# A change to a kernel

A Trainium2 kernel in Tile. Each change is traced through the code before it is run; then its result is given, and at the end why.

## The inputs

The reference program's inputs, by name, type and shape:

~~~text
x: float32 [4, 1024, 512]
cond_1024: float32 [4, 512]
mask_BxS_bf1: bool [4, 1024]
L0_cond_torus_dist: float32 [1, 1024, 1024]
L0_cond_ln1_g: float32 [512]
L0_cond_ln1_b: float32 [512]
L0_cond_Wqkv: float32 [512, 1536]
L0_cond_Wout: float32 [512, 512]
L0_cond_torus_scale: float32 [16]
L0_cond_ln2_g: float32 [512]
L0_cond_ln2_b: float32 [512]
L0_cond_W1: float32 [512, 2048]
L0_cond_b1: float32 [2048]
L0_cond_W2: float32 [2048, 512]
L0_cond_b2: float32 [512]
L0_cond_Wt: float32 [512, 1024]
L0_cond_bt: float32 [1024]
L1_cond_g1: float32 [512]
L1_cond_w_ada1: float32 [1024, 512]
L1_cond_b_ada1: float32 [1024]
L1_cond_w_qkv: float32 [1536, 512]
L1_cond_b_qkv: float32 [1536]
L1_cond_w_proj: float32 [512, 512]
L1_cond_b_proj: float32 [512]
L1_cond_g2: float32 [512]
L1_cond_w_ada2: float32 [1024, 512]
L1_cond_b_ada2: float32 [1024]
L1_cond_w_fc1: float32 [2048, 512]
L1_cond_b_fc1: float32 [2048]
L1_cond_w_fc2: float32 [512, 2048]
L1_cond_b_fc2: float32 [512]
~~~

## The kernel

This version passes the check below. Parts that the changes do not touch are left out, as marked.

~~~python
from contextlib import ExitStack
import concourse.bass as bass
import concourse.tile as tile
from concourse import mybir
from concourse._compat import with_exitstack
from concourse.masks import make_identity
F32 = mybir.dt.float32
BF16 = mybir.dt.bfloat16
U8 = mybir.dt.uint8
AF = mybir.ActivationFunctionType
ALU = mybir.AluOpType
AX = mybir.AxisListType
PSUM = bass.MemoryType.PSUM
DRAM = bass.MemoryType.DRAM
P = 128
B, L, D, H, F = 4, 1024, 512, 16, 2048
HD = D // H
KT = D // P
FT = F // P
LT = L // P
NT = B * LT
NHG = D // P
HPG = H // NHG
QC = 256
NQ = QC // P
EPS = 1e-5
RMS_EPS = 1e-6
FMAX = 3.0e38
BIG = 1e30
MAGIC = 12582912.0
SCALE = float(HD) ** -0.5
ALL = {
# ... lines 33 to 35 left out
def two_blocks(ctx: ExitStack, tc: tile.TileContext, a: dict, out: bass.AP):
    nc = tc.nc
    const = ctx.enter_context(tc.tile_pool(name="const", bufs=1))
    dram = ctx.enter_context(tc.tile_pool(name="dram", bufs=1, space=DRAM))
    def column(name, n):
        t = const.tile([P, n], F32, name=f"col_{name}")
        nc.scalar.dma_start(t, a[name].rearrange("(t p) -> p t", p=P))
        return t
    def row(pool, name, parts=P):
        v = a[name]
        t = pool.tile([parts, v.shape[0]], F32, name=f"row_{name}")
        nc.scalar.dma_start(t, v.partition_broadcast(parts))
        return t
    ident = const.tile([P, P], F32, name="ident")
    make_identity(nc, ident)
    identb = const.tile([P, P], BF16, name="identb")
    nc.vector.tensor_copy(identb, ident)
    ones = const.tile([P, P], F32, name="ones")
    nc.gpsimd.memset(ones, 1.0)
    onesb = const.tile([P, P], BF16, name="onesb")
    nc.gpsimd.memset(onesb, 1.0)
    eps_ln = const.tile([P, 1], F32, name="eps_ln")
    nc.gpsimd.memset(eps_ln, EPS)
    eps_rms = const.tile([P, 1], F32, name="eps_rms")
    nc.gpsimd.memset(eps_rms, RMS_EPS)
    g1c, b1c = column("L0_cond_ln1_g", KT), column("L0_cond_ln1_b", KT)
    g2c, b2c = column("L0_cond_ln2_g", KT), column("L0_cond_ln2_b", KT)
    btc = column("L0_cond_bt", 2 * KT)
    bf1c = column("L0_cond_b1", FT)
    tscale = row(const, "L0_cond_torus_scale")
    mod_a = const.tile([P, KT, B], F32, name="mod_a")
    mod_b = const.tile([P, KT, B], F32, name="mod_b")
    ada_rows = {
        n: [dram.tile([2, D], F32, name=f"ada{n}_{b}") for b in range(B)] for n in (1, 2)
    }
    squares = const.tile([P, NT], F32, name="squares")
    wf1 = dram.tile([P, KT, F], BF16, name="wf1_q")
    wf2 = dram.tile([P, FT, D], BF16, name="wf2_q")
    x1, x2, x3 = (
        [dram.tile([P, D], F32, name=f"x{n}_{t}") for t in range(NT)] for n in (1, 2, 3)
    )
    def copy(i, o, x):
        if i % 2:
            nc.vector.tensor_copy(o, x)
        else:
            nc.scalar.copy(o, x)
    def norm_stats(small, xs):
        n = len(xs)
        mv = small.tile([P, n, 2], F32, name="mv")
        for i, x in enumerate(xs):
            st = small.tile([P, 6], F32, name="bnst")
            nc.vector.bn_stats(st, x)
            nc.vector.bn_aggr(mv[:, i, :], st)
        rstd = small.tile([P, n], F32, name="rstd")
        nc.scalar.activation(rstd, mv[:, :, 1], AF.Sqrt, bias=eps_ln)
        nc.vector.reciprocal(rstd, rstd)
        return mv, rstd
    def quantise(small, src, dst, wmean, deq):
        am = small.tile([src.shape[0], 1], F32, name="am")
        nc.vector.tensor_reduce(am, src, AX.X, ALU.max, apply_absolute_value=True)
        s = factors(small, am, wmean, deq)
        nc.vector.tensor_scalar(src, src, s, MAGIC, ALU.mult, ALU.add)
        nc.gpsimd.tensor_scalar(dst, src, 1.0, -MAGIC, ALU.mult, ALU.add)
    def factors(small, am, wmean, deq):
        n = am.shape[0]
        nc.vector.tensor_scalar(am, am, EPS, 1.0 / 127.0, ALU.max, ALU.mult)
        s = small.tile([n, 1], F32, name="qs")
        nc.vector.reciprocal(s, am)
        nc.vector.tensor_scalar_mul(deq, am, wmean[:n])
        return s
    def ternary(stage, small, psum, mean, src, dst):
        shape = list(src[0].shape)
        size = shape[1] * shape[2]
        def load(view):
            w = stage.tile([P, F], F32, name="wpiece")[:, :size]
            nc.sync.dma_start(w.rearrange("p (m n) -> p m n", m=shape[1]), view)
            return w
        part = small.tile([P, len(src)], F32, name="part", tag="part")
# ... lines 114 to 122 left out
        tot = psum.tile([P, len(src)], F32, name="tot", tag="mm")
# ... lines 124 to 126 left out
        s = small.tile([P, 1], F32, name="ws", tag="ws")
        nc.vector.reciprocal(s, mean)
        w = load(src[0])
        for t in range(len(src)):
# ... lines 131 to 134 left out
            if isinstance(dst[t], tuple):
                q = stage.tile([P, F], BF16, name="wpiece_q", bufs=1)[:, :size]
# ... lines 137 to 144 left out
    def attention(pools, parts, softmax, clean, masked, pieces, early):
        small, pts, ots, op, ps_s, ps_mm, ps_acc = pools
        begin, half, exp = softmax
        stats, prep, qkv, project = parts
        heads, sums, pt, es, lows, o_tiles, mask, accs = {}, {}, {}, {}, {}, {}, {}, {}
        def start(u, j):
            es[u, j] = begin(u[0], u[1], u[2] * NQ + u[3], j)
        def scores(u, c):
            b, hg, qc, qi = u
            qt = qc * NQ + qi
            if c == 0:
                if qi == 0:
                    sums[b, hg, qc] = small.tile([P, NQ, HPG], F32, name="sums")
                lows[u] = small.tile([P, HPG, 2], F32, name="low")
            qT, kT, _ = heads[b, hg]
            s = [ps_s.tile([P, 512], F32, name="scores", tag="s") for _ in range(HPG)]
# ... lines 161 to 175 left out
        def weigh(u, j):
            exp(es[u, j], lows[u][:, j, 1:2], sums[u[:3]][:, u[3], j : j + 1])
        def turn(u, j, h2, engine):
            b, hg, qc, qi = u
            if qi == 0:
                pt[b, hg, qc, j, h2] = pts.tile([P, LT // 2, QC], F32, name="pt", tag=f"pt{h2}")
            tr = ps_mm.tile([P, LT // 2, P], F32, name="tr", tag="mm")
            for k in range(LT // 2):
                nc.tensor.transpose(
                    tr[:, k, :], es[u, j][:, bass.ts(h2 * (LT // 2) + k, P)], ident
                )
            engine(pt[b, hg, qc, j, h2][:, :, bass.ts(qi, P)], tr)
        def product(pair, k):
            b, hg, qc = pair
            if k == 0:
                accs[pair] = ps_acc.tile([P, 2, QC], F32, name="acc", tag="acc")
            acc, v = accs[pair][:, 0, :], heads[b, hg][2]
            for j in range(HPG):
                nc.tensor.matmul(
                    acc[j * HD : (j + 1) * HD, :],
                    lhsT=v[:, k, j * HD : (j + 1) * HD],
                    rhs=pt[b, hg, qc, j, k // (LT // 2)][:, k % (LT // 2), :],
                    start=(k == 0), stop=(k == LT - 1),
                )
        def take(pair):
            o_t = ots.tile([P, QC], F32, name="o_t")
            clean(o_t, accs[pair][:, 0, :])
            r = sums.pop(pair)
            nc.vector.reciprocal(r, r)
            nc.vector.tensor_scalar_max(r, r, 0.0)
            return pair, o_t, r
        def back(pair, o_t, r):
            b, hg, qc = pair
            tr = accs.pop(pair)[:, 1, :].rearrange("p (n q) -> p n q", n=NQ)
            for q in range(NQ):
                nc.tensor.transpose(tr[:, q, :], o_t[:, bass.ts(q, P)], ident)
            for q in range(NQ):
                if hg == 0:
                    o_tiles[b, qc * NQ + q] = op.tile([P, D], F32, name="o")
                nc.vector.tensor_tensor(
                    o_tiles[b, qc * NQ + q][:, bass.ts(hg, P)].rearrange(
                        "p (j d) -> p j d", j=HPG
                    ),
                    tr[:, q, :].rearrange("p (j d) -> p j d", j=HPG),
                    r[:, q, :].unsqueeze(2).to_broadcast([P, HPG, HD]),
                    ALU.mult,
                )
        units = [
# ... lines 224 to 230 left out
        SL = 8
        n_stats, n_prep, n_qkv, n_proj = pieces
        plan = {}
        def spread(gen, n, first, last):
            slots = [s for s in range(first, last) if s % SL > 5 or (s % 4 and s // SL % 2 == 0)]
            for p in range(n):
                plan.setdefault(slots[p * len(slots) // n], []).append((gen, 1))
            plan.setdefault(last - 1, []).append((gen, 1000))
        def in_turn(*gens):
            gens = list(gens)
            while gens:
                gen = gens.pop(0)
                for free in gen:
                    yield free
                    if free:
                        gens.append(gen)
                        break
        for b in range(B):
            first = b * NHG * nu
            if b:
                at = first - nu
                spread(stats(b), n_stats, SL * (at - 2 * nu), SL * (at - nu if early else at))
                spread(prep(b), n_prep, SL * (at - nu if early else at), SL * (at + 4))
                spread(qkv(b, 0, heads), n_qkv, SL * (at + 4), SL * first)
            for hg in range(1, NHG):
                at = first + (hg - 1) * nu
                gen = qkv(b, hg, heads)
                if b and hg == 1:
                    both = in_turn(project(b - 1, o_tiles), gen)
                    spread(both, n_proj + n_qkv, SL * (at + 2) + 2, SL * (at + nu))
                else:
                    spread(gen, n_qkv, SL * (at + 1), SL * (at + nu))
        end = len(units)
        spread(project(B - 1, o_tiles), n_proj, SL * (end + 2) + 2, SL * (end + nu))
        for gen in (stats(0), prep(0), qkv(0, 0, heads)):
            for _ in gen:
                pass
        mask[0] = masked(0)
        for j in range(HPG):
            start(units[0], j)
        ready = None
        with tc.manual_schedule(engines=ALL):
            for i in range(end + nu):
                now = units[i] if i < end else None
                old = units[i - 1] if 0 < i <= end else None
                pair = units[i - 3][:3] if i % 2 and 3 <= i < end + 3 else None
                for c in range(2):
                    if now:
                        scores(now, c)
                    if c:
                        groups = (2, 0), (3, 0), (2, 1), (3, 1)
                        exps = [(now, 0), (now, 1)] if now else []
                        steps = (), (4, 5, 6, 7), (), ()
                    else:
                        groups = (0, 0), (0, 1), (1, 0), (1, 1)
                        exps = [(old, 2), (old, 3)] if old else []
                        steps = (), (0, 1, 2, 3), (), ()
                    for k in range(4):
# ... lines 289 to 301 left out
                        elif ready and k == 0:
                            back(*ready)
                            ready = None
                        for gen, n in plan.get(SL * i + 4 * c + k, ()):
                            for _ in range(n):
                                if next(gen, None) is None:
                                    break
                    if i + 1 < end:
                        after = units[i + 1]
                        if c == 0 and after[0] not in mask:
                            mask[after[0]] = masked(after[0])
                        for j in (0, 1) if c == 0 else (2, 3):
                            start(after, j)
    def exponentials(e, low, total):
        nc.scalar.activation(e, e, AF.Exp, bias=low, scale=-1.0, accum_out=total)
    with ExitStack() as st:
        wp = st.enter_context(tc.tile_pool(name="l0w", bufs=1))
        wqkv = wp.tile([P, KT, 3 * D], F32, name="wqkv")
        wout = wp.tile([P, KT, D], F32, name="wout")
        xp = st.enter_context(tc.tile_pool(name="l0x", bufs=5))
        def load_x(b, t):
            x = xp.tile([P, D], F32, name="x_in")
            nc.sync.dma_start(x, a["x"][b, bass.ts(t, P), :])
            return x
        with tc.tile_pool(name="mod", bufs=1) as ap, tc.tile_pool(
            name="mod_ps", bufs=1, space=PSUM
        ) as ps:
            gT = ap.tile([P, KT, B], F32, name="gT")
            nc.sync.dma_start(gT, a["condT"].rearrange("(t p) b -> p t b", p=P))
            wt = ap.tile([P, KT, 2 * D], F32, name="wt")
            nc.sync.dma_start(wt, a["L0_cond_Wt"].rearrange("(t p) n -> p t n", p=P))
            nc.scalar.activation(gT, gT, AF.Gelu_apprx_tanh)
            tp_ps = ps.tile([P, 2 * KT, B], F32, name="tp_ps", tag="mm")
            for m in range(2 * KT):
                for k in range(KT):
                    nc.tensor.matmul(
                        tp_ps[:, m, :],
                        lhsT=wt[:, k, bass.ts(m, P)],
                        rhs=gT[:, k, :],
                        start=(k == 0),
                        stop=(k == KT - 1),
                    )
            tp = ap.tile([P, 2 * KT, B], F32, name="tp")
            nc.vector.tensor_tensor(
                tp, tp_ps, btc.unsqueeze(2).to_broadcast([P, 2 * KT, B]), ALU.add
            )
            for o, v in ((mod_a, g1c), (mod_b, b1c)):
                nc.vector.scalar_tensor_tensor(
                    o, tp[:, :KT, :], 1.0, v.unsqueeze(2).to_broadcast([P, KT, B]),
                    ALU.add, ALU.mult,
                )
            nc.vector.tensor_tensor(mod_b, mod_b, tp[:, KT:, :], ALU.add)
        for k in range(KT):
            nc.sync.dma_start(wqkv[:, k, :], a["L0_cond_Wqkv"][bass.ts(k, P), :])
        nc.sync.dma_start(wout, a["L0_cond_Wout"].rearrange("(t p) n -> p t n", p=P))
        tmp = st.enter_context(tc.tile_pool(name="l0t", bufs=2))
        hp = st.enter_context(tc.tile_pool(name="l0h", bufs=1))
        qkvp = st.enter_context(tc.tile_pool(name="l0qkv", bufs=2))
        dp = st.enter_context(tc.tile_pool(name="l0d", bufs=2))
        sp = st.enter_context(tc.tile_pool(name="l0s", bufs=9))
        pts = st.enter_context(tc.tile_pool(name="l0pt", bufs=6))
        op = st.enter_context(tc.tile_pool(name="l0o", bufs=LT))
        small = st.enter_context(tc.tile_pool(name="l0small", bufs=4))
        ps_s = st.enter_context(tc.tile_pool(name="l0ps_s", bufs=4, space=PSUM))
        ps_mm = st.enter_context(tc.tile_pool(name="l0ps_mm", bufs=3, space=PSUM))
        ps_acc = st.enter_context(tc.tile_pool(name="l0ps_acc", bufs=1, space=PSUM))
        hT, rows = {}, {}
        def masked(b):
            m8 = tmp.tile([P, L], U8, name="m8", bufs=1)
            nc.sync.dma_start(m8, a["mask"][b].partition_broadcast(P))
            m = tmp.tile([P, L], BF16, name="maskb")
            nc.gpsimd.tensor_scalar(m, m8, -BIG, BIG, ALU.mult, ALU.add)
            return m
        def stats(b):
            mv = small.tile([P, LT, 2], F32, name="mv")
            for t in range(LT):
                st = small.tile([P, 6], F32, name="bnst")
                nc.vector.bn_stats(st, load_x(b, t))
                nc.vector.bn_aggr(mv[:, t, :], st)
                yield True
            rstd = small.tile([P, LT], F32, name="rstd")
            nc.scalar.activation(rstd, mv[:, :, 1], AF.Sqrt, bias=eps_ln)
            nc.vector.reciprocal(rstd, rstd)
            rows[b] = mv, rstd
            yield True
        def prep(b):
            mv, rstd = rows.pop(b)
            hT[b] = hp.tile([P, KT, L], F32, name="hT")
            xs = []
            for t in range(LT):
                x = load_x(b, t)
                nc.vector.tensor_scalar(
                    x, x, mv[:, t, 0:1], rstd[:, t : t + 1], ALU.subtract, ALU.mult
                )
                xs.append(x)
                yield True
                if t % 4 < 3:
                    continue
                yield True
                yield True
                for k in range(KT):
                    tr = ps_mm.tile([P, 4, P], F32, name="tr_x", tag="mm")
                    for i in range(4):
                        nc.tensor.transpose(tr[:, i, :], xs[i][:, bass.ts(k, P)], ident)
                    nc.scalar.activation(
                        hT[b][:, k, bass.ts(t // 4, 512)],
                        tr.rearrange("p t q -> p (t q)"),
                        AF.Identity,
                        scale=mod_a[:, k, b : b + 1],
                        bias=mod_b[:, k, b : b + 1],
                    )
                    yield True
                xs = []
        def qkv(b, hg, heads):
            qT = qkvp.tile([P, L], F32, name="qT")
            kT = qkvp.tile([P, L], F32, name="kT")
            v = qkvp.tile([P, LT, P], F32, name="v")
            heads[b, hg] = qT, kT, v
            for half in range(2):
                for n, o in ((0, qT), (1, kT)):
                    mm = ps_mm.tile([P, 512], F32, name="qk_ps", tag="mm")
                    for k in range(KT):
                        nc.tensor.matmul(
                            mm,
                            lhsT=wqkv[:, k, bass.ds(n * D + hg * P, P)],
                            rhs=hT[b][:, k, bass.ts(half, 512)],
                            start=(k == 0),
                            stop=(k == KT - 1),
                        )
                        if k < KT - 1:
                            yield False
                    if n == 0:
                        nc.scalar.mul(o[:, bass.ts(half, 512)], mm, -SCALE)
                    else:
                        nc.vector.tensor_copy(o[:, bass.ts(half, 512)], mm)
                    yield True
                mm = ps_mm.tile([P, 4, P], F32, name="v_ps", tag="mm")
                for i in range(4):
                    for k in range(KT):
                        nc.tensor.matmul(
                            mm[:, i, :],
                            lhsT=hT[b][:, k, bass.ts(half * 4 + i, P)],
                            rhs=wqkv[:, k, bass.ds(2 * D + hg * P, P)],
                            start=(k == 0),
                            stop=(k == KT - 1),
                        )
                    if i < 3:
                        yield False
                nc.scalar.copy(v[:, half * 4 : half * 4 + 4, :], mm)
                yield True
        dists = {}
        def begin(b, hg, qt, j):
            if j == 0:
                dists[qt] = dp.tile([P, L], F32, name="dist")
                nc.sync.dma_start(dists[qt], a["L0_cond_torus_dist"][0, bass.ts(qt, P), :])
            h = hg * HPG + j
            e = sp.tile([P, L], F32, name="e")
            nc.gpsimd.tensor_scalar(
                e, dists[qt], tscale[:, h : h + 1], 1.0, ALU.mult, ALU.mult
            )
            return e
        def half_l0(e, low, c, s):
            e = e[:, bass.ts(c, 512)]
            nc.vector.tensor_tensor_reduce(
                out=e, in0=s, in1=e, op0=ALU.add, op1=ALU.min, scale=1.0,
                scalar=low[:, 0:1] if c else 3.0e38, accum_out=low[:, c : c + 1],
            )
        def clean(o, x):
            nc.vector.tensor_scalar(o, x, -FMAX, FMAX, ALU.max, ALU.min)
        def project(b, o_tiles):
            def turned(t):
                o = o_tiles.pop((b, t))
                tr = ps_mm.tile([P, KT, P], F32, name="tr_ot", tag="mm")
                for k in range(KT):
                    nc.tensor.transpose(tr[:, k, :], o[:, bass.ts(k, P)], ident)
                oT = tmp.tile([P, KT, P], F32, name="oT")
                copy(t, oT, tr)
                return oT
            oT = turned(0)
            yield True
            for t in range(LT):
                x = load_x(b, t)
                after = turned(t + 1) if t + 1 < LT else None
                yield True
                mm = ps_mm.tile([P, D], F32, name="out_ps", tag="mm")
                for k in range(KT):
                    nc.tensor.matmul(
                        mm, lhsT=oT[:, k, :], rhs=wout[:, k, :],
                        start=(k == 0), stop=(k == KT - 1),
                    )
                    if k == 1:
                        yield False
                nc.vector.tensor_tensor(x, mm, x, ALU.add)
                nc.sync.dma_start(x1[b * LT + t], x)
                oT = after
                yield True
        attention(
            (small, pts, tmp, op, ps_s, ps_mm, ps_acc), (stats, prep, qkv, project),
            (begin, half_l0, exponentials), clean, masked,
            (LT + 1, LT + 2 * KT + 4, 24, 1 + 3 * LT), early=False,
        )
    w1p = ctx.enter_context(tc.tile_pool(name="l1w", bufs=1))
    wq1 = w1p.tile([P, KT, NHG, 3 * P], BF16, name="wq1")
    wp1 = w1p.tile([P, KT, D], BF16, name="wp1")
    mv2 = w1p.tile([P, NT, 2], F32, name="mv2")
    rms2 = w1p.tile([P, NT], F32, name="rms2")
    means = {n: w1p.tile([P, 1], F32, name=f"mean_{n}") for n in ("q", "p", "a1", "a2", 1, 2)}
    xqT, deqs = {}, {}
    def modulate(pool, x, rstd, rows):
        xn = pool.tile([P, D], F32, name="xn")
        nc.vector.scalar_tensor_tensor(xn, x, rstd, rows[:, 0, :], ALU.mult, ALU.mult)
        nc.gpsimd.tensor_tensor(xn, xn, rows[:, 1, :], ALU.add)
        return xn
    def ada_load(pool, n, b):
        t = pool.tile([P, 2, D], F32, name="ada")
        for i in range(2):
            nc.sync.dma_start(t[:, i, :], ada_rows[n][b][i].partition_broadcast(P))
        return t
    def row_scale(b, n):
        at = slice(b * LT, (b + n) * LT)
        mean, r = mv2[:, at, 0], rms2[:, at]
        nc.vector.tensor_tensor(r, mean, mean, ALU.mult)
        nc.vector.tensor_tensor(r, r, mv2[:, at, 1], ALU.add)
        nc.scalar.activation(r, r, AF.Sqrt, bias=eps_rms)
        nc.vector.reciprocal(r, r)
    def turn_bf16(psum, q, dst):
        tr = psum.tile([P, KT, P], BF16, name="tr_q", tag="mm")
        for k in range(KT):
            nc.tensor.transpose(tr[:, k, :], q[:, bass.ts(k, P)], identb)
        nc.scalar.copy(dst, tr)
    def quantised_input(b, pools):
        adap, xp, tmp, small, psum, home = pools
        rows = ada_load(adap, 1, b)
        xqT[b] = home.tile([P, KT, L], BF16, name="xqT")
        deqs[b] = w1p.tile([P, LT], F32, name="deqs", bufs=2)
        xns, xqs = {}, {}
        for t in range(LT + 4):
            if t < LT:
                at = b * LT + t
                x = xp.tile([P, D], F32, name="xr")
                nc.sync.dma_start(x, x2[at])
                xns[t] = modulate(tmp, x, rms2[:, at : at + 1], rows)
            if 0 <= t - 2 < LT:
                xqs[t - 2] = tmp.tile([P, D], BF16, name="xq")
# ... lines 546 to 551 left out
    TB = 4
    with ExitStack() as st:
        wp = st.enter_context(tc.tile_pool(name="f0w", bufs=1))
        w1 = wp.tile([P, KT, F], F32, name="w1")
        w2 = wp.tile([P, FT, D], F32, name="w2")
        hp = st.enter_context(tc.tile_pool(name="f0h", bufs=2))
        xp = st.enter_context(tc.tile_pool(name="f0x", bufs=2 * TB))
        xin = st.enter_context(tc.tile_pool(name="f0xin", bufs=2))
        tmp = st.enter_context(tc.tile_pool(name="f0t", bufs=3))
        stage = st.enter_context(tc.tile_pool(name="f0st", bufs=2))
        adap = st.enter_context(tc.tile_pool(name="f0ada", bufs=1))
        small = st.enter_context(tc.tile_pool(name="f0small", bufs=2))
        ps_mm = st.enter_context(tc.tile_pool(name="f0ps", bufs=4, space=PSUM))
        ps_acc = st.enter_context(tc.tile_pool(name="f0ps_acc", bufs=1, space=PSUM))
        b2r = row(wp, "L0_cond_b2")
        def groups(name, m):
            view = a[name].rearrange("(t p) n -> p t n", p=P)
            return [view[:, bass.ts(t, m), :] for t in range(view.shape[1] // m)]
        def modulation(n, cqT, c_deq):
            wb = adap.tile([P, KT, 2 * D], BF16, name="wada")
# ... lines 572 to 577 left out
            deq = adap.tile([B, 1], F32, name="deq_a")
            nc.vector.tensor_tensor(deq, c_deq, means[f"a{n}"][:B], ALU.mult)
            emb = adap.tile([B, 2, D], F32, name="emb")
            yield
            for half in range(2):
                yield
                e_ps = ps_mm.tile([B, D], F32, name="e_ps", tag="mm")
# ... lines 585 to 597 left out
        def beside():
# ... lines 599 to 602 left out
            c = adap.tile([B, D], F32, name="cond")
            nc.sync.dma_start(c, a["cond_1024"])
            one = adap.tile([P, 1], F32, name="one")
            nc.gpsimd.memset(one, 1.0)
            yield
            cq = adap.tile([B, D], BF16, name="cq")
            c_deq = adap.tile([B, 1], F32, name="c_deq")
            quantise(small, c, cq, one, c_deq)
            yield
            cqT_ps = ps_mm.tile([P, KT, B], BF16, name="cqT_ps", tag="mm")
            for k in range(KT):
                nc.tensor.transpose(cqT_ps[:, k, :], cq[:, bass.ts(k, P)], identb[:B, :B])
            cqT = adap.tile([P, KT, B], BF16, name="cqT")
# ... lines 616 to 629 left out
        def norm(blk):
            xs = []
            for i in range(TB):
                x = xp.tile([P, D], F32, name="xr")
# ... lines 634 to 637 left out
            for i in range(TB):
                x = tmp.tile([P, D], F32, name="xh", bufs=4)
# ... lines 640 to 644 left out
        def turn(xh, hT, k):
            tr = ps_mm.tile([P, TB, P], F32, name="tr", tag="mm")
            for i in range(TB):
                nc.tensor.transpose(tr[:, i, :], xh[i][:, bass.ts(k, P)], ident)
            nc.vector.tensor_scalar(
                hT[:, k, :], tr.rearrange("p t q -> p (t q)"),
                g2c[:, k : k + 1], b2c[:, k : k + 1], ALU.mult, ALU.add,
            )
        def first(hT, hid, f):
            mm = ps_mm.tile([P, TB * P], F32, name="h_ps", tag="mm")
            for k in range(KT):
                nc.tensor.matmul(
                    mm, lhsT=w1[:, k, bass.ts(f, P)], rhs=hT[:, k, :],
                    start=(k == 0), stop=(k == KT - 1),
                )
            hid[f] = tmp.tile([P, TB * P], F32, name="hid")
            nc.scalar.activation(hid[f], mm, AF.Gelu_apprx_tanh, bias=bf1c[:, f : f + 1])
        def second(accs, hid, f):
            g = hid.pop(f)
            for i in range(TB):
                nc.tensor.matmul(
                    accs[i], lhsT=g[:, bass.ts(i, P)], rhs=w2[:, f, :],
                    start=(f == 0), stop=(f == FT - 1),
                )
        def finish(blk, xs, accs):
            for i in range(TB):
                x = xs[i]
                nc.vector.tensor_tensor(x, accs[i], x, ALU.add)
                nc.gpsimd.tensor_tensor(x, x, b2r, ALU.add)
                nc.sync.dma_start(x2[blk * TB + i], x)
        def measure(blk, xs):
            for i in range(TB):
                bn = small.tile([P, 6], F32, name="bnst")
                nc.vector.bn_stats(bn, xs[i])
                nc.vector.bn_aggr(mv2[:, blk * TB + i, :], bn)
        nblk = NT // TB
        xs, xh = norm(0)
# ... lines 682 to 688 left out
        hT = hp.tile([P, KT, TB * P], F32, name="hT")
# ... lines 690 to 692 left out
        with tc.manual_schedule(engines=ALL):
            hid, done = {}, None
            for blk in range(nblk):
                accs = [ps_acc.tile([P, D], F32, name=f"acc{i}") for i in range(TB)]
                for f in range(FT):
# ... lines 698 to 702 left out
                    if f == 4 and blk + 1 < nblk:
                        xs_next, xh = norm(blk + 1)
                        hT_next = hp.tile([P, KT, TB * P], F32, name="hT")
# ... lines 706 to 717 left out
    with ExitStack() as st:
        sp = st.enter_context(tc.tile_pool(name="a1s", bufs=9))
        pts = st.enter_context(tc.tile_pool(name="a1pt", bufs=6))
        qkvp = st.enter_context(tc.tile_pool(name="a1qkv", bufs=2))
        hp = st.enter_context(tc.tile_pool(name="a1h", bufs=1))
        cp = st.enter_context(tc.tile_pool(name="a1c", bufs=1))
        bq = row(cp, "b_qkv")
        bp = row(cp, "L1_cond_b_proj")
        adap = st.enter_context(tc.tile_pool(name="a1ada", bufs=1))
        tmp = st.enter_context(tc.tile_pool(name="a1t", bufs=3))
        xp = st.enter_context(tc.tile_pool(name="a1x", bufs=5))
        op = st.enter_context(tc.tile_pool(name="a1o", bufs=LT))
        small = st.enter_context(tc.tile_pool(name="a1small", bufs=4))
        ps_s = st.enter_context(tc.tile_pool(name="a1ps_s", bufs=4, space=PSUM))
        ps_mm = st.enter_context(tc.tile_pool(name="a1ps_mm", bufs=3, space=PSUM))
        ps_acc = st.enter_context(tc.tile_pool(name="a1ps_acc", bufs=1, space=PSUM))
        def load_x2(b, t):
            x = xp.tile([P, D], F32, name="xr")
            nc.sync.dma_start(x, x2[b * LT + t])
            return x
        row_scale(1, B - 1)
        def stats(b):
            return iter(())
        def prep(b):
            home = hp if b % 2 else w1p
            return quantised_input(b, (adap, xp, tmp, small, ps_mm, home)) if b else iter(())
        def qkv(b, hg, heads):
            qkT = qkvp.tile([P, 2, L], F32, name="qkT")
            v = qkvp.tile([P, LT, P], F32, name="v")
            heads[b, hg] = qkT[:, 0, :], qkT[:, 1, :], v
            cols = bq[:, bass.ts(hg, 3 * P)]
            qks = {}
            for pair in range(LT // 2 + 1):
                if pair < LT // 2:
                    qk = qks[pair] = tmp.tile([P, 2, 2 * P], F32, name="qk", bufs=2)
                    for i in range(2):
                        t = pair * 2 + i
                        mm = ps_mm.tile([P, 3 * P], F32, name="qkv_ps", tag="mm")
                        for k in range(KT):
                            nc.tensor.matmul(
                                mm, lhsT=xqT[b][:, k, bass.ts(t, P)], rhs=wq1[:, k, hg, :],
                                start=(k == 0), stop=(k == KT - 1),
                            )
                        deq = deqs[b][:, t : t + 1]
                        nc.vector.scalar_tensor_tensor(
                            qk[:, i, :], mm[:, : 2 * P], deq, cols[:, : 2 * P],
                            ALU.mult, ALU.add,
                        )
                        nc.vector.scalar_tensor_tensor(
                            v[:, t, :], mm[:, 2 * P :], deq, cols[:, 2 * P :],
                            ALU.mult, ALU.add,
                        )
                        yield True
                if pair == 0:
                    continue
                qk = qks.pop(pair - 1)
                tr = ps_mm.tile([P, 2, 2, P], F32, name="tr_qk", tag="mm")
                for n in range(2):
                    for i in range(2):
                        nc.tensor.transpose(tr[:, n, i, :], qk[:, i, bass.ts(n, P)], ident)
                nc.scalar.copy(
                    qkT[:, :, bass.ts(pair - 1, 2 * P)], tr.rearrange("p n i q -> p n (i q)")
                )
                yield True
        def begin(b, hg, qt, j):
            return sp.tile([P, L], F32, name="e")
        def half_l1(e, low, c, s):
            nc.vector.tensor_scalar(
                e[:, bass.ts(c, 512)], s, -SCALE, low[:, 0:1] if c else 3.0e38,
                ALU.mult, ALU.min, accum_out=low[:, c : c + 1],
            )
        def project(b, o_tiles):
            oqs, oqTs, deq, xs = {}, {}, {}, {}
            for t in range(LT + 4):
                if t < LT:
                    oqs[t] = tmp.tile([P, D], BF16, name="xq")
                    deq[t] = small.tile([P, 1], F32, name="deq")
                    quantise(small, o_tiles.pop((b, t)), oqs[t], means["p"], deq[t])
                if 0 <= t - 1 < LT:
                    oqTs[t - 1] = tmp.tile([P, KT, P], BF16, name="oqT")
                    turn_bf16(ps_mm, oqs.pop(t - 1), oqTs[t - 1])
                    xs[t - 1] = load_x2(b, t - 1)
                if 0 <= t - 3 < LT:
                    mm = ps_mm.tile([P, D], F32, name="out_ps", tag="mm")
                    for k in range(KT):
                        nc.tensor.matmul(
                            mm, lhsT=oqTs[t - 3][:, k, :], rhs=wp1[:, k, :],
                            start=(k == 0), stop=(k == KT - 1),
                        )
                    x = xs[t - 3]
                    nc.vector.scalar_tensor_tensor(x, mm, deq[t - 3], x, ALU.mult, ALU.add)
                    nc.gpsimd.tensor_tensor(x, x, bp, ALU.add)
                    nc.sync.dma_start(x3[b * LT + t - 3], x)
                if 0 <= t - 4:
                    at = b * LT + t - 4
                    sq = tmp.tile([P, D], F32, name="sq", bufs=1)
                    nc.scalar.activation(
                        sq, xs.pop(t - 4), AF.Square, accum_out=squares[:, at : at + 1]
                    )
                yield True
        attention(
            (small, pts, tmp, op, ps_s, ps_mm, ps_acc), (stats, prep, qkv, project),
            (begin, half_l1, exponentials), nc.scalar.copy, lambda b: None,
            (0, LT + 4, 12, LT + 4), early=True,
        )
    with ExitStack() as st:
        wp = st.enter_context(tc.tile_pool(name="f1w", bufs=1))
        w1 = wp.tile([P, KT, F], BF16, name="wf1")
        w2 = wp.tile([P, FT, D], BF16, name="wf2")
        b1r = row(wp, "L1_cond_b_fc1")
        b2r = row(wp, "L1_cond_b_fc2")
        magic = wp.tile([P, 1], F32, name="magic")
        nc.gpsimd.memset(magic, MAGIC)
        small = st.enter_context(tc.tile_pool(name="f1small", bufs=6))
        ps_h = st.enter_context(tc.tile_pool(name="f1ps_h", bufs=2, space=PSUM))
        ps_tr = st.enter_context(tc.tile_pool(name="f1ps_tr", bufs=2, space=PSUM))
        ps_o = st.enter_context(tc.tile_pool(name="f1ps_o", bufs=2, space=PSUM))
        adap = st.enter_context(tc.tile_pool(name="f1ada", bufs=2))
        tmp = st.enter_context(tc.tile_pool(name="f1t", bufs=3))
        xp = st.enter_context(tc.tile_pool(name="f1x", bufs=LT + 2))
        rows, xs, xns, xqs, xqTs, hs, hqs, hqTs, outs = {}, {}, {}, {}, {}, {}, {}, {}, {}
        HALF = F // 2
        rstd = wp.tile([P, NT], F32, name="rms_f")
        nc.scalar.activation(rstd, squares, AF.Sqrt, bias=eps_rms, scale=1.0 / D)
        nc.vector.reciprocal(rstd, rstd)
        for k in range(KT):
            nc.sync.dma_start(w1[:, k, :], wf1[:, k, :])
        def normed(t):
            if t % LT == 0:
                rows[t // LT] = ada_load(adap, 2, t // LT)
            xs[t] = xp.tile([P, D], F32, name="xr")
            nc.sync.dma_start(xs[t], x3[t])
            xns[t] = modulate(tmp, xs[t], rstd[:, t : t + 1], rows[t // LT])
        def quantised(t):
            xn = xns.pop(t)
            am = small.tile([P, 1], F32, name="am")
            nc.vector.tensor_reduce(am, xn, AX.X, ALU.max, apply_absolute_value=True)
            deq = small.tile([P, 1], F32, name="deq_x")
            s = factors(small, am, means[1], deq)
            nc.scalar.activation(xn, xn, AF.Identity, bias=magic, scale=s)
            xq = tmp.tile([P, D], BF16, name="xq")
            nc.scalar.activation(xq, xn, AF.Copy, bias=-MAGIC)
            xqs[t] = xq, deq
        def turned(t):
            xq, deq = xqs.pop(t)
            tr = ps_tr.tile([P, KT, P], BF16, name="tr_x", tag="tr")
            for k in range(KT):
                nc.tensor.transpose(tr[:, k, :], xq[:, bass.ts(k, P)], identb)
            xqT = tmp.tile([P, KT, P], BF16, name="xqT")
            nc.scalar.copy(xqT, tr)
            xqTs[t] = xqT, deq
        def hidden(t, half):
            xqT, deq = xqTs[t]
            if half == 0:
                hs[t] = tmp.tile([P, F], F32, name="h")
            mm = ps_h.tile([P, 2, 512], F32, name="h_ps")
# ... lines 874 to 886 left out
        def hidden_quantised(t):
            h = hs.pop(t)
            am = small.tile([P, 1], F32, name="am")
            nc.vector.tensor_reduce(am, h, AX.X, ALU.max, apply_absolute_value=True)
            deq = small.tile([P, 1], F32, name="deq_h")
            s = factors(small, am, means[2], deq)
            nc.gpsimd.tensor_scalar(h, h, s, MAGIC, ALU.mult, ALU.add)
            hq = tmp.tile([P, F], BF16, name="hq")
            nc.gpsimd.tensor_scalar(hq, h, 1.0, -MAGIC, ALU.mult, ALU.add)
            hqs[t] = hq, deq
        def hidden_turned(t):
            hq, deq = hqs.pop(t)
            hqT = tmp.tile([P, FT, P], BF16, name="hqT")
            for half in range(2):
                tr = ps_tr.tile([P, FT // 2, P], BF16, name="tr_h", tag="tr")
                for k in range(FT // 2):
                    nc.tensor.transpose(
                        tr[:, k, :], hq[:, bass.ts(half * (FT // 2) + k, P)], identb
                    )
                nc.scalar.copy(hqT[:, bass.ts(half, FT // 2), :], tr)
            hqTs[t] = hqT, deq
        def second(t):
            hqT, deq = hqTs.pop(t)
            mm = ps_o.tile([P, D], F32, name="o_ps", tag="o")
            for k in range(FT):
                nc.tensor.matmul(
                    mm, lhsT=hqT[:, k, :], rhs=w2[:, k, :],
                    start=(k == 0), stop=(k == FT - 1),
                )
            outs[t] = mm, deq
        def stored(t):
            mm, deq = outs.pop(t)
            x = xs.pop(t)
            nc.vector.scalar_tensor_tensor(x, mm, deq, x, ALU.mult, ALU.add)
            nc.gpsimd.tensor_tensor(x, x, b2r, ALU.add)
            nc.sync.dma_start(out[t // LT, bass.ts(t % LT, P), :], x)
        with tc.manual_schedule(engines=ALL):
            for i in range(-3, NT + 4):
                def step(part, t, *more):
                    if 0 <= t < NT:
                        part(t, *more)
# ... lines 928 to 939 left out
_PLAIN = [
# ... lines 941 to 946 left out
def kernel(**inputs):
# ... lines 948 to 965 left out
    for name, v in host.items():
        v = _np.ascontiguousarray(v)
        arrays[f"in_{name}_dram"] = v
        args[name] = nc.dram_tensor(
            f"in_{name}_dram", v.shape, mybir.dt.from_np(v.dtype), kind="ExternalInput"
        ).ap()
    out = nc.dram_tensor("out_0_dram", (B, L, D), F32, kind="ExternalOutput").ap()
# ... lines 973 to 977 left out
~~~

## The check

Each version is built for the chip and then run in the instruction-level simulator with its race detector on. The run must end, and the outputs must be finite and agree with the reference within bounds. A version can fail by a data race, a semaphore race, a deadlock, NaN or inf, wrong values, a read of memory that it has not written, or a refusal by the build. The simulator fills memory that was never written with NaN and refuses most reads of bytes that still belong to an earlier tile. Tile gives a tile its slot at its first write; tiles of one tag take their slots in the order in which the code first writes them, while other ready work may be reordered; a deadlock over slots is found when the kernel is built.

## Change 1, to the kernel above

~~~diff
--- before.py
+++ after.py
@@ -37,10 +37,6 @@
     nc = tc.nc
     const = ctx.enter_context(tc.tile_pool(name="const", bufs=1))
     dram = ctx.enter_context(tc.tile_pool(name="dram", bufs=1, space=DRAM))
-    def column(name, n):
-        t = const.tile([P, n], F32, name=f"col_{name}")
-        nc.scalar.dma_start(t, a[name].rearrange("(t p) -> p t", p=P))
-        return t
     def row(pool, name, parts=P):
         v = a[name]
         t = pool.tile([parts, v.shape[0]], F32, name=f"row_{name}")
@@ -58,10 +54,19 @@
     nc.gpsimd.memset(eps_ln, EPS)
     eps_rms = const.tile([P, 1], F32, name="eps_rms")
     nc.gpsimd.memset(eps_rms, RMS_EPS)
-    g1c, b1c = column("L0_cond_ln1_g", KT), column("L0_cond_ln1_b", KT)
-    g2c, b2c = column("L0_cond_ln2_g", KT), column("L0_cond_ln2_b", KT)
-    btc = column("L0_cond_bt", 2 * KT)
-    bf1c = column("L0_cond_b1", FT)
+    vectors = {
+        "L0_cond_bt": 2 * KT, "L0_cond_ln1_g": KT, "L0_cond_ln1_b": KT, "L0_cond_ln2_g": KT,
+        "L0_cond_ln2_b": KT, "L0_cond_b1": FT,
+    }
+    nv = sum(vectors.values())
+    vrows = const.tile([nv, P], F32, name="vrows")
+    vcols = const.tile([P, nv], F32, name="vcols")
+    columns, at = [], 0
+    for name, n in vectors.items():
+        nc.scalar.dma_start(vrows[at : at + n, :], a[name].rearrange("(t p) -> t p", p=P))
+        columns.append(vcols[:, at : at + n])
+        at += n
+    btc, g1c, b1c, g2c, b2c, bf1c = columns
     tscale = row(const, "L0_cond_torus_scale")
     mod_a = const.tile([P, KT, B], F32, name="mod_a")
     mod_b = const.tile([P, KT, B], F32, name="mod_b")
@@ -229,7 +234,7 @@
         ]
         nu = L // P
         SL = 8
-        n_stats, n_prep, n_qkv, n_proj = pieces
+        n_stats, n_prep, n_qkv, n_proj, n_begun, late = pieces
         plan = {}
         def spread(gen, n, first, last):
             slots = [s for s in range(first, last) if s % SL > 5 or (s % 4 and s // SL % 2 == 0)]
@@ -262,9 +267,13 @@
                     spread(gen, n_qkv, SL * (at + 1), SL * (at + nu))
         end = len(units)
         spread(project(B - 1, o_tiles), n_proj, SL * (end + 2) + 2, SL * (end + nu))
-        for gen in (stats(0), prep(0), qkv(0, 0, heads)):
-            for _ in gen:
-                pass
+        begun = qkv(0, 0, heads)
+        for gen, n in ((stats(0), 1000), (prep(0), 1000), (begun, n_begun)):
+            for _ in range(n):
+                if next(gen, None) is None:
+                    break
+        for s, n in enumerate(late):
+            plan.setdefault(s, []).insert(0, (begun, n))
         mask[0] = masked(0)
         for j in range(HPG):
             start(units[0], j)
@@ -314,6 +323,14 @@
                             start(after, j)
     def exponentials(e, low, total):
         nc.scalar.activation(e, e, AF.Exp, bias=low, scale=-1.0, accum_out=total)
+    def turned_input(hT, b, k, c, xs, psum):
+        tr = psum.tile([P, 4, P], F32, name="tr_x", tag="mm")
+        for i in range(4):
+            nc.tensor.transpose(tr[:, i, :], xs[i][:, bass.ts(k, P)], ident)
+        nc.scalar.activation(
+            hT[:, k, bass.ts(c, 512)], tr.rearrange("p t q -> p (t q)"), AF.Identity,
+            scale=mod_a[:, k, b : b + 1], bias=mod_b[:, k, b : b + 1],
+        )
     with ExitStack() as st:
         wp = st.enter_context(tc.tile_pool(name="l0w", bufs=1))
         wqkv = wp.tile([P, KT, 3 * D], F32, name="wqkv")
@@ -323,56 +340,113 @@
             x = xp.tile([P, D], F32, name="x_in")
             nc.sync.dma_start(x, a["x"][b, bass.ts(t, P), :])
             return x
-        with tc.tile_pool(name="mod", bufs=1) as ap, tc.tile_pool(
-            name="mod_ps", bufs=1, space=PSUM
-        ) as ps:
-            gT = ap.tile([P, KT, B], F32, name="gT")
-            nc.sync.dma_start(gT, a["condT"].rearrange("(t p) b -> p t b", p=P))
-            wt = ap.tile([P, KT, 2 * D], F32, name="wt")
-            nc.sync.dma_start(wt, a["L0_cond_Wt"].rearrange("(t p) n -> p t n", p=P))
-            nc.scalar.activation(gT, gT, AF.Gelu_apprx_tanh)
-            tp_ps = ps.tile([P, 2 * KT, B], F32, name="tp_ps", tag="mm")
-            for m in range(2 * KT):
-                for k in range(KT):
-                    nc.tensor.matmul(
-                        tp_ps[:, m, :],
-                        lhsT=wt[:, k, bass.ts(m, P)],
-                        rhs=gT[:, k, :],
-                        start=(k == 0),
-                        stop=(k == KT - 1),
-                    )
-            tp = ap.tile([P, 2 * KT, B], F32, name="tp")
-            nc.vector.tensor_tensor(
-                tp, tp_ps, btc.unsqueeze(2).to_broadcast([P, 2 * KT, B]), ALU.add
-            )
-            for o, v in ((mod_a, g1c), (mod_b, b1c)):
-                nc.vector.scalar_tensor_tensor(
-                    o, tp[:, :KT, :], 1.0, v.unsqueeze(2).to_broadcast([P, KT, B]),
-                    ALU.add, ALU.mult,
-                )
-            nc.vector.tensor_tensor(mod_b, mod_b, tp[:, KT:, :], ALU.add)
-        for k in range(KT):
-            nc.sync.dma_start(wqkv[:, k, :], a["L0_cond_Wqkv"][bass.ts(k, P), :])
-        nc.sync.dma_start(wout, a["L0_cond_Wout"].rearrange("(t p) n -> p t n", p=P))
         tmp = st.enter_context(tc.tile_pool(name="l0t", bufs=2))
         hp = st.enter_context(tc.tile_pool(name="l0h", bufs=1))
         qkvp = st.enter_context(tc.tile_pool(name="l0qkv", bufs=2))
         dp = st.enter_context(tc.tile_pool(name="l0d", bufs=2))
         sp = st.enter_context(tc.tile_pool(name="l0s", bufs=9))
-        pts = st.enter_context(tc.tile_pool(name="l0pt", bufs=6))
-        op = st.enter_context(tc.tile_pool(name="l0o", bufs=LT))
         small = st.enter_context(tc.tile_pool(name="l0small", bufs=4))
         ps_s = st.enter_context(tc.tile_pool(name="l0ps_s", bufs=4, space=PSUM))
         ps_mm = st.enter_context(tc.tile_pool(name="l0ps_mm", bufs=3, space=PSUM))
         ps_acc = st.enter_context(tc.tile_pool(name="l0ps_acc", bufs=1, space=PSUM))
-        hT, rows = {}, {}
+        with tc.tile_pool(name="mod", bufs=1) as ap, tc.manual_schedule(engines=ALL):
+            TQ = 2 * D // 4
+            gT = ap.tile([P, KT, B], F32, name="gT")
+            nc.sync.dma_start(gT, a["condT"].rearrange("(t p) b -> p t b", p=P))
+            xs = [ap.tile([P, D], F32, name=f"x0_{t}") for t in range(LT)]
+            wt = ap.tile([P, KT, 2 * D], F32, name="wt")
+            for t in range(4):
+                nc.sync.dma_start(xs[t], a["x"][0, bass.ts(t, P), :])
+            for k in range(KT):
+                nc.scalar.dma_start(wt[:, k, :], a["L0_cond_Wt"][bass.ts(k, P), :])
+            for t in range(4, LT):
+                nc.sync.dma_start(xs[t], a["x"][0, bass.ts(t, P), :])
+            wq = a["L0_cond_Wqkv"].rearrange("(t p) (m n) -> p t m n", p=P, m=3)
+            wq_sb = wqkv.rearrange("p t (m n) -> p t m n", m=3)
+            for k in range(KT):
+                nc.sync.dma_start(wq_sb[:, k, :, :P], wq[:, k, :, :P])
+            m0 = tmp.tile([P, L], U8, name="m8", bufs=1)
+            nc.sync.dma_start(m0, a["mask"][0].partition_broadcast(P))
+            dist0 = dp.tile([P, L], F32, name="dist")
+            nc.sync.dma_start(dist0, a["L0_cond_torus_dist"][0, :P, :])
+            for k in range(KT):
+                nc.sync.dma_start(wq_sb[:, k, :, P:], wq[:, k, :, P:])
+            nc.sync.dma_start(wout, a["L0_cond_Wout"].rearrange("(t p) n -> p t n", p=P))
+            nc.scalar.activation(gT, gT, AF.Gelu_apprx_tanh)
+            v_ps = ps_mm.tile([P, nv], F32, name="v_ps", tag="mm")
+            nc.tensor.transpose(v_ps, vrows, ident[:nv, :nv])
+            nc.vector.tensor_copy(vcols, v_ps)
+            mv = ap.tile([P, LT, 2], F32, name="mv0")
+            rstd = ap.tile([P, LT], F32, name="rstd0")
+            def measure(t):
+                bn = small.tile([P, 6], F32, name="bnst")
+                nc.vector.bn_stats(bn, xs[t])
+                nc.vector.bn_aggr(mv[:, t, :], bn)
+            def normed(ts):
+                at = slice(ts[0], ts[-1] + 1)
+                nc.scalar.activation(rstd[:, at], mv[:, at, 1], AF.Sqrt, bias=eps_ln)
+                nc.vector.reciprocal(rstd[:, at], rstd[:, at])
+                for t in ts:
+                    nc.vector.tensor_scalar(
+                        xs[t], xs[t], mv[:, t, 0:1], rstd[:, t : t + 1],
+                        ALU.subtract, ALU.mult,
+                    )
+            for t in range(4):
+                measure(t)
+            normed(range(4))
+            tp4 = ps_mm.tile([P, TQ], F32, name="tp4", tag="mm")
+            for k in range(KT):
+                for j in range(4):
+                    nc.tensor.matmul(
+                        tp4[j * 32 : j * 32 + B, :], lhsT=gT[:, k, :],
+                        rhs=wt[:, k, bass.ts(j, TQ)], start=(k == 0), stop=(k == KT - 1),
+                    )
+            tpr = ap.tile([P, TQ], F32, name="tpr")
+            nc.gpsimd.memset(tpr, 0.0)
+            for j in range(4):
+                nc.vector.tensor_copy(tpr[j * 32 : j * 32 + B, :], tp4[j * 32 : j * 32 + B, :])
+            tp_ps = ps_mm.tile([P, TQ // P, 4, 32], F32, name="tp_ps", tag="mm")
+            for n in range(TQ // P):
+                nc.tensor.transpose(
+                    tp_ps[:, n].rearrange("p j b -> p (j b)"), tpr[:, bass.ts(n, P)], ident
+                )
+            tp = ap.tile([P, 2 * KT, B], F32, name="tp")
+            nc.vector.tensor_tensor(
+                tp.rearrange("p (j n) b -> p j n b", j=4),
+                tp_ps.rearrange("p n j b -> p j n b")[:, :, :, :B],
+                btc.rearrange("p (j n) -> p j n", j=4).unsqueeze(3).to_broadcast(
+                    [P, 4, TQ // P, B]
+                ),
+                ALU.add,
+            )
+            for o, v in ((mod_a, g1c), (mod_b, b1c)):
+                nc.vector.scalar_tensor_tensor(
+                    o, tp[:, :KT, :], 1.0, v.unsqueeze(2).to_broadcast([P, KT, B]),
+                    ALU.add, ALU.mult,
+                )
+            nc.vector.tensor_tensor(mod_b, mod_b, tp[:, KT:, :], ALU.add)
+            for t in range(4, LT):
+                measure(t)
+            normed(range(4, LT))
+            hT0 = hp.tile([P, KT, L], F32, name="hT")
+            for c in range(2):
+                for k in range(KT):
+                    turned_input(hT0, 0, k, c, xs[4 * c : 4 * c + 4], ps_mm)
+        pts = st.enter_context(tc.tile_pool(name="l0pt", bufs=6))
+        op = st.enter_context(tc.tile_pool(name="l0o", bufs=LT))
+        hT, rows = {0: hT0}, {}
         def masked(b):
-            m8 = tmp.tile([P, L], U8, name="m8", bufs=1)
-            nc.sync.dma_start(m8, a["mask"][b].partition_broadcast(P))
+            if b == 0:
+                m8 = m0
+            else:
+                m8 = tmp.tile([P, L], U8, name="m8", bufs=1)
+                nc.sync.dma_start(m8, a["mask"][b].partition_broadcast(P))
             m = tmp.tile([P, L], BF16, name="maskb")
             nc.gpsimd.tensor_scalar(m, m8, -BIG, BIG, ALU.mult, ALU.add)
             return m
         def stats(b):
+            if b == 0:
+                return
             mv = small.tile([P, LT, 2], F32, name="mv")
             for t in range(LT):
                 st = small.tile([P, 6], F32, name="bnst")
@@ -385,6 +459,8 @@
             rows[b] = mv, rstd
             yield True
         def prep(b):
+            if b == 0:
+                return
             mv, rstd = rows.pop(b)
             hT[b] = hp.tile([P, KT, L], F32, name="hT")
             xs = []
@@ -400,16 +476,7 @@
                 yield True
                 yield True
                 for k in range(KT):
-                    tr = ps_mm.tile([P, 4, P], F32, name="tr_x", tag="mm")
-                    for i in range(4):
-                        nc.tensor.transpose(tr[:, i, :], xs[i][:, bass.ts(k, P)], ident)
-                    nc.scalar.activation(
-                        hT[b][:, k, bass.ts(t // 4, 512)],
-                        tr.rearrange("p t q -> p (t q)"),
-                        AF.Identity,
-                        scale=mod_a[:, k, b : b + 1],
-                        bias=mod_b[:, k, b : b + 1],
-                    )
+                    turned_input(hT[b], b, k, t // 4, xs, ps_mm)
                     yield True
                 xs = []
         def qkv(b, hg, heads):
@@ -449,11 +516,14 @@
                         yield False
                 nc.scalar.copy(v[:, half * 4 : half * 4 + 4, :], mm)
                 yield True
-        dists = {}
+        dists, ahead = {}, [dist0]
         def begin(b, hg, qt, j):
             if j == 0:
-                dists[qt] = dp.tile([P, L], F32, name="dist")
-                nc.sync.dma_start(dists[qt], a["L0_cond_torus_dist"][0, bass.ts(qt, P), :])
+                if ahead:
+                    dists[qt] = ahead.pop()
+                else:
+                    dists[qt] = dp.tile([P, L], F32, name="dist")
+                    nc.sync.dma_start(dists[qt], a["L0_cond_torus_dist"][0, bass.ts(qt, P), :])
             h = hg * HPG + j
             e = sp.tile([P, L], F32, name="e")
             nc.gpsimd.tensor_scalar(
@@ -498,7 +568,7 @@
         attention(
             (small, pts, tmp, op, ps_s, ps_mm, ps_acc), (stats, prep, qkv, project),
             (begin, half_l0, exponentials), clean, masked,
-            (LT + 1, LT + 2 * KT + 4, 24, 1 + 3 * LT), early=False,
+            (LT + 1, LT + 2 * KT + 4, 24, 1 + 3 * LT, 12, [2] * 6), early=False,
         )
     w1p = ctx.enter_context(tc.tile_pool(name="l1w", bufs=1))
     wq1 = w1p.tile([P, KT, NHG, 3 * P], BF16, name="wq1")
@@ -818,7 +888,7 @@
         attention(
             (small, pts, tmp, op, ps_s, ps_mm, ps_acc), (stats, prep, qkv, project),
             (begin, half_l1, exponentials), nc.scalar.copy, lambda b: None,
-            (0, LT + 4, 12, LT + 4), early=True,
+            (0, LT + 4, 12, LT + 4, 8, [1] * 4), early=True,
         )
     with ExitStack() as st:
         wp = st.enter_context(tc.tile_pool(name="f1w", bufs=1))
~~~

### Trace

1. Hunks in order.
- `column` is removed, with its six DMAs.
- New `vrows` [40,128] and `vcols` [128,40] in `const` (nv = 8+4+4+4+4+16 = 40); the six columns become slices of `vcols`.
- `pieces` gains `n_begun`, `late`.
- `qkv(0, 0, heads)` runs only `n_begun` steps up front; the rest goes into `plan` slots 0 onward.
- New helper `turned_input`, tag "mm".
- The prologue is rewritten in a manual schedule: pool `mod` (gT, xs, wt, mv0, rstd0, tpr, tp), PSUM `v_ps`, `tp4`, `tp_ps` in `ps_mm`, `m0`, `dist0`, `hT0`, split `wqkv` loads. `pts` and `op` open afterwards.
- `masked(0)` uses `m0`; `stats(0)` and `prep(0)` return at once.
- `prep` calls `turned_input`.
- `begin` takes `dist0` on its first call.
- L0 pieces gain `12, [2] * 6`; L1 pieces gain `8, [1] * 4`.

2. `vcols`: who writes it before a read? `vrows` rows 0–7 bt, 8–11, 12–15, 16–19, 20–23, 24–39 are all written by DMA, in the order of the unpacking `btc, g1c, b1c, g2c, b2c, bf1c`. `nc.tensor.transpose(v_ps, vrows, ident[:nv, :nv])` gives [128,40] fp32, 160 bytes, one bank. `tensor_copy(vcols, v_ps)` is traced before the first read of `btc`. Element (p,t) is vector[t·128+p], as `column` gave.

3. `tp4`: do four groups in one bank clear each other? TQ = 256, 1 KiB per partition. Group j writes partitions 32j..32j+3. The Trainium skill, PSUM — Partial Sum Buffer, states that a first matmul clears bits over the bank only on the quadrants it writes, and that groups in different quadrants are independent. With k = 0 each j starts its own quadrant, and k = 1..3 accumulate. All four use rows 0–127, so they are column tiles, not row tiles. The copies read only the 4 written partitions at starts 0/32/64/96, into `tpr` already set by `memset(tpr, 0.0)`, so the transposes read no unwritten bytes. The GpSimd memset targets SBUF.

4. `tp` index. `tp_ps[p,n,j,b]` = tpr[32j+b, 128n+p] = output column 256j+128n+p, so m = 2j+n. This matches `"p (j n) b -> p j n b", j=4` on both `tp` and `btc`. One PSUM input, three free dims; 1 KiB. mod_a and mod_b are unchanged from there.

5. Space in the prologue, KiB per partition: l0w 24+8, l0x 10, l0t 1+4+4+2 = 11, l0h 16, l0qkv 24, l0d 8, l0s 36, giving 137. `mod` adds 16 (xs) + 16 (wt) + about 1.5. `pts` (2 tags × 6 × 4 = 48) plus `op` (16) is 64 and opens after `mod` closes, so the later peak, which grows only by about 0.7 in `const`, stays the larger. PSUM is 4+3+1 = 8 banks, and `mod_ps` is gone.

6. Slots in the prologue. "mm" order is v_ps, tp4, tp_ps, then eight tr_x; each has its reader traced before the next allocation needs the slot. `m0` (bufs=1) is read by `masked(0)` before `masked(1)` reloads. `dist0` is qt = 0, and the first `begin` is units[0], j = 0, qt = 0. The first `wq_sb[:, k, :, :P]` load covers columns n·512..n·512+127, which is exactly what hg = 0 reads. `stats` and `prep` still contain `yield`, so the early `return` leaves an empty generator.

7. L0 `qkv` counts. Per half: q 3+1, k 3+1, v 3+1 = 12 yields, 24 in total, agreeing with `n_qkv` = 24. `n_begun` = 12 ends after `scalar.copy(v[:, 0:4])`. Written: qT[:, :512], kT[:, :512], v tiles 0–3. The late steps run as follows:
- slot 0 (i=0, c=0, k=0): q half 1, k=0 and 1.
- slot 1: q k=2, then k=3 and `nc.scalar.mul` into qT[:, 512:].
- slot 2: kT matmuls k=0 and 1.
- slot 3: k=2, then k=3 and `tensor_copy` into kT[:, 512:].
- slots 4, 5: v i=0,1; then i=2, i=3 and the copy.

6×2 = 12, so the generator is fully consumed.

8. Is kT[:, 512:] traced before its read? `scores(now, c)` comes at the top of each c. c=0 precedes slot 0; c=1 follows slot 3, `SL * i + 4 * c + k` = 3. The matmul lines of `scores` are left out. The printed lines show score tiles [P,512] and `half_l0` taking `e[:, bass.ts(c, 512)]`, so c names the key half: c=0 needs kT[:, :512], c=1 needs kT[:, 512:], written in slot 3. Unit 0 has qt = 0, inside qT[:, :512]. v tiles 4–7 are read by `product` steps (4,5,6,7) with `pair` first set at i = 3, slot 28 or later, after slot 5.

9. Can a held "mm" tile in L0 deadlock? `qk_ps` stays open across slots 0–1 and 2–3, and `v_ps` across 4–5. At i = 0 `old` is None, and `turn` for groups (0,0).. and (2,0).. works on exponentials whose last pair comes from `old`; lines 289–301 are left out. Even with one `tr` allocated in between, three slots cover one held tile plus tiles whose evacuation `engine(pt..., tr)` follows at once. Collision with hg = 1: `spread(gen, n_qkv, SL * (at + 1), ...)` starts at slot 8, after the last late slot 5. `insert(0, ...)` therefore meets empty lists.

10. L1 `qkv` counts. Yields: pair 0: 2; pairs 1–3: 2+1 each; pair 4: 1; total 12, agreeing with `n_qkv`. Steps: 1–2 (t0,t1); 3–4 (t2,t3); 5 copy of pair 0, columns 0–255; 6–7 (t4,t5); 8 copy of pair 1, columns 256–511. So `n_begun` = 8 leaves q and k columns 0–511 written before `scores(units[0], 0)`. Late steps: slot 0 t6, slot 1 t7, slot 2 copy of pair 2 (512–767), slot 3 copy of pair 3 (768–1023). All land before `scores(now, 1)`. Tag `qk`, bufs=2: qks[3] is first written in step 9, and it needs the slot of qks[1], whose transposes were traced in step 8. Each step allocates and evacuates its own "mm" tile.

11. Neighbours on the engines. The removed `mod` block took only Tile-generated waits with it. On VectorE, the two-SBUF-input ops (`scalar_tensor_tensor`, `tensor_tensor(mod_b, ...)`) start at partition 0. The `tpr` copies have a single PSUM input. On ScalarE the order is wt DMAs, Gelu, Sqrt, Sqrt, Identity ×8; each depends only on work traced earlier. The sync queue's DMAs all target first-use slots (`m8`, `dist`, `mod` tiles, `l0w`), so none waits for a slot. `tp4`'s readers are on VectorE, after the stop matmuls of that tile.

12. Weighing. No fault follows from the printed lines. The riskiest new access is the read of kT[:, 512:] by `scores(units[0], 1)`, in both layers. It is closed by `plan.setdefault(s, []).insert(0, (begun, n))` with `[2] * 6` and `[1] * 4`, which place the last k write in slot 3. Next in risk is the four-quadrant accumulation in `tp4`, closed by the `j * 32` offsets. The forecast is a pass, with residual doubt from the unprinted lines of `scores` and 289–301.

Verdict before the run: it passes the check (chance of passing: 77 in 100).

### Result

The version passed the check. It also gave the right result on a Trainium2 chip.

## Why change 1 passed

A near version failed with a data race:

~~~text
PsumBankConflict: PSUM bank conflict (core 0): PE WRITE(tp_ps_316) and the earlier PE WRITE(tp_ps_316) both use PSUM bank 5, partitions 0-31, and nothing orders them: the earlier instruction is PE instruction #19 and engine PE is only synchronized with PE instructions through #17. PSUM collision: two Tensor Engine matmuls from different row tiles (stationary operands at SBUF partitions 0 and 32, tiling mode 32x128) write the same PSUM bank quadrant (partitions 0-127 and 0-127) without ordering. The PE array runs different row tiles of one tiling mode concurrently; on trn2 this is NRT error 1004 (PSUM_COLLISION) at 4 or more fp32 columns per matmul and silently wrong sums at 1-2 columns.
[cut]
~~~

From that version to this one:

~~~diff
--- before.py
+++ after.py
@@ -403,16 +403,20 @@
                     )
             tpr = ap.tile([P, TQ], F32, name="tpr")
+            nc.gpsimd.memset(tpr, 0.0)
             for j in range(4):
                 nc.vector.tensor_copy(tpr[j * 32 : j * 32 + B, :], tp4[j * 32 : j * 32 + B, :])
-            tp_ps = ps_mm.tile([P, 2 * KT, B], F32, name="tp_ps", tag="mm")
-            for m in range(2 * KT):
-                j, n = m * P // TQ, m * P % TQ
-                rows4 = slice(j * 32, j * 32 + B)
+            tp_ps = ps_mm.tile([P, TQ // P, 4, 32], F32, name="tp_ps", tag="mm")
+            for n in range(TQ // P):
                 nc.tensor.transpose(
-                    tp_ps[:, m, :], tpr[rows4, n : n + P], ident[rows4, rows4]
+                    tp_ps[:, n].rearrange("p j b -> p (j b)"), tpr[:, bass.ts(n, P)], ident
                 )
             tp = ap.tile([P, 2 * KT, B], F32, name="tp")
             nc.vector.tensor_tensor(
-                tp, tp_ps, btc.unsqueeze(2).to_broadcast([P, 2 * KT, B]), ALU.add
+                tp.rearrange("p (j n) b -> p j n b", j=4),
+                tp_ps.rearrange("p n j b -> p j n b")[:, :, :, :B],
+                btc.rearrange("p (j n) -> p j n", j=4).unsqueeze(3).to_broadcast(
+                    [P, 4, TQ // P, B]
+                ),
+                ALU.add,
             )
             for o, v in ((mod_a, g1c), (mod_b, b1c)):
~~~

The easiest place to break was the turn of `tpr` into `tp_ps`. The projection lies in `tpr` at partitions 0, 32, 64 and 96. The near version transposed `tpr[rows4, n : n + P]`, so its eight transposes came from four row tiles, all writing one PSUM tile. The message names stationary operands at SBUF partitions 0 and 32, whose matmuls write PSUM bank 5. With `j = m * P // TQ`, partition 32 is first used at m = 2. One `v_ps` transpose and 16 `tp4` matmuls make 17 PE instructions, so #19 is likely m = 1 and the later write m = 2.

The Trainium skill, PSUM — Partial Sum Buffer, gives the rule: different row tiles may not use one bank at once and software must order them, while column tiles on disjoint partitions may. It agrees with the message on error 1004 at 4 or more columns; these writes had B = 4.

The passing line, `tpr[:, bass.ts(n, P)], ident`, reads all 128 partitions from partition 0, so both transposes are full-array and no second row tile exists. That read covers 112 partitions that the copies never write; `nc.gpsimd.memset(tpr, 0.0)` writes them first (omitting it: not run). `[:, :, :, :B]` drops the padding. `tp4` uses column tiles at `j * 32`.

The trace in hindsight. The forecast was right. No step tested the `tp_ps` transposes for row tiles, the fault of the near version: step 3 applied that test to `tp4` alone and closed the memset read; step 4 checked the indices. Steps 7, 8 and 10 closed the late `qkv` writes, and their counts hold.

Step 5 is false in "grows only by about 0.7 in `const`": 672 bytes are added and 160 removed, 512 net before padding.

Step 6 (`units[0]`), step 8 (`scores`) and step 9 (the `turn` calls) rested on left-out lines. The pass settles those doubts: nothing read `kT` unwritten, and the "mm" slots did not deadlock.

To carry over. When a change adds matmuls or transposes that write one PSUM tile, check the start partition of each one's SBUF operands: different starts (0, 32, 64, 96) in one tiling mode are row tiles of that mode and must not write the same PSUM bank quadrant unordered. If the operand is read over all 128 partitions instead, check that every partition was written first.
